# A change to a kernel

A Trainium2 kernel in raw Bass. Each change is traced through the code before it is run; then its result is given, and at the end why.

## The inputs

From the reference program:

~~~python
kernel_name = 'mk_vit_tower_d2_tok_img768_r4_ce2e4a'
~~~

The reference program's inputs, by name, type and shape:

~~~text
x: float32 [64, 3, 128, 128]
L0_tok_W: float32 [192, 3, 16, 16]
L0_tok_b: float32 [192]
L0_tok_alpha_w: float32 []
L0_tok_alpha_a: float32 []
L0_attn_Wq: float32 [192, 192]
L0_attn_bq: float32 [192]
L0_attn_Wk: float32 [192, 192]
L0_attn_bk: float32 [192]
L0_attn_Wv: float32 [192, 192]
L0_attn_bv: float32 [192]
L0_attn_Wo: float32 [192, 192]
L0_attn_bo: float32 [192]
L0_attn_proj: float32 [128, 16]
L0_ffn_ln1_g: float32 [192]
L0_ffn_ln1_b: float32 [192]
L0_ffn_in_proj_w: float32 [576, 192]
L0_ffn_in_proj_b: float32 [576]
L0_ffn_out_proj_w: float32 [192, 192]
L0_ffn_out_proj_b: float32 [192]
L0_ffn_ln2_g: float32 [192]
L0_ffn_ln2_b: float32 [192]
L0_ffn_router_w: float32 [8, 192]
L0_ffn_router_b: float32 [8]
L0_ffn_w1: float32 [8, 192, 768]
L0_ffn_b1: float32 [8, 768]
L0_ffn_w2: float32 [8, 768, 192]
L0_ffn_b2: float32 [8, 192]
L1_attn_norm_weight: float32 [192]
L1_attn_in_proj_weight: float32 [768, 192]
L1_attn_conv_weight: float32 [384, 1, 4]
L1_attn_conv_bias: float32 [384]
L1_attn_x_proj_weight: float32 [33, 384]
L1_attn_dt_proj_weight: float32 [384, 1]
L1_attn_dt_proj_bias: float32 [384]
L1_attn_A_log: float32 [384, 16]
L1_attn_D: float32 [384]
L1_attn_out_norm_weight: float32 [384]
L1_attn_out_proj_weight: float32 [192, 384]
L1_ffn_g1: float32 [192]
L1_ffn_b1: float32 [192]
L1_ffn_g2: float32 [192]
L1_ffn_b2: float32 [192]
L1_ffn_Wr: float32 [192]
L1_ffn_br: float32 []
L1_ffn_Wq: float32 [192, 192]
L1_ffn_bq: float32 [192]
L1_ffn_Wk: float32 [192, 192]
L1_ffn_bk: float32 [192]
L1_ffn_Wv: float32 [192, 192]
L1_ffn_bv: float32 [192]
L1_ffn_Wo: float32 [192, 192]
L1_ffn_bo: float32 [192]
L1_ffn_Wm: float32 [192, 192]
L1_ffn_bm: float32 [192]
L1_ffn_W1: float32 [192, 768]
L1_ffn_bf1: float32 [768]
L1_ffn_W2: float32 [768, 192]
L1_ffn_bf2: float32 [192]
~~~

## The kernel

This version passes the check below. Parts that the changes do not touch are left out, as marked.

~~~python
from contextlib import ExitStack
import concourse.bass as bass
from concourse import mybir
F32 = mybir.dt.float32
BF16 = mybir.dt.bfloat16
ALU = mybir.AluOpType
ACT = mybir.ActivationFunctionType
AX = mybir.AxisListType
P = 128
IMAGES = 64
SEQ = 64
TOKENS = IMAGES * SEQ
D = 192
DC = D // 2
HEADS = 12
DH = D // HEADS
TILES = TOKENS // P
TPG = 4
GROUPS = TILES // TPG
GT = TPG * P
PATCH_K = 3 * 16 * 16
PKC = PATCH_K // P
FEATURES = 128
EXPERTS = 8
FF = 768
# ... lines 26 to 31 stand in the diff
LN_EPS = 1e-5
FEATURE_EPS = 1e-6
POOL_EPS = 1e-6
ROUTED = max(1, int(round(0.15 * SEQ)))
LOG_EXP = "natural_log_exp_and_others"
# ... lines 37 to 43 stand in the diff
    at, out = 0, {}
    for name, n in parts:
        out[name] = (at, n)
        at += n
    return out, at
W97_AT, W97_N = offsets(W97)
ROWS_AT, ROWS_N = offsets(ROWS)
COLS_AT, COLS_N = offsets(COLS)
ROWP_DT, ROWP_BF2, ROWP_BM, ROWP_N = 0, INNER, INNER + D, INNER + 2 * D
class Count:
    def __init__(self, sem, base=0):
        self.sem, self.base, self.n = sem, base, 0
    def inc(self, ins):
        self.n += 1
        return ins.then_inc(self.sem, 1)
    def link(self, eng, ins):
        self.inc(ins)
        eng.wait_ge(self.sem, self.base + self.n)
# ... lines 62 to 74 left out
def make_core(nc, ctx):
    c = Core()
    def sb(name, shape, dt=F32):
        return ctx.enter_context(nc.sbuf_tensor(name, shape, dt))
    c.h = sb("h", [P, TILES, D])
    c.x1 = sb("x1", [P, TILES, D])
    c.w = sb("w97", [DC + 1, 2, W97_N])
    c.cols = sb("cols", [P, COLS_N])
    c.rows = sb("rows", [P, ROWS_N])
    c.rowp = sb("rowp", [1, ROWP_N])
    c.ident = sb("ident", [P, P])
    c.same = sb("same", [P, P])
    c.lower = sb("lower", [P, P])
    c.ones = sb("ones", [P, P])
# ... lines 89 to 95 left out
def col(c, name):
    at, n = COLS_AT[name]
    return c.cols[:, at:at + n]
def tile_view(x, g, j):
    return x[:, bass.ds(g * TPG + j, 1), :].rearrange("p a d -> p (a d)")
def token_stats(nc, dve, c, link, x):
# ... lines 102 to 105 left out
    mean, var, t = c.mv[:, 0, :], c.mv[:, 1, :], c.rstd[:, 0, :]
# ... lines 107 to 112 left out
    link(dve, nc.vector.scalar_tensor_tensor(out=t, in0=t, scalar=0.25, in1=t, op0=ALU.mult, op1=ALU.mult))
    link(dve, nc.vector.tensor_tensor(var, var, t, ALU.add))
def norm_factors_dve(nc, dve, c, link, s_var, s_guess, twice):
    mean, var = c.mv[:, 0, :], c.mv[:, 1, :]
    r, nm, r2, nm2, v, t = (c.rstd[:, i, :] for i in range(6))
    for turn in range(2 if twice else 1):
# ... lines 119 to 130 left out
    link(dve, nc.vector.scalar_tensor_tensor(out=nm, in0=mean, scalar=-1.0, in1=r, op0=ALU.mult, op1=ALU.mult))
    if twice:
        link(dve, nc.vector.tensor_tensor(r2, r2, r, ALU.mult))
        link(dve, nc.vector.scalar_tensor_tensor(out=nm2, in0=mean, scalar=-1.0, in1=r2, op0=ALU.mult, op1=ALU.mult))
def norm_factors_act(nc, act, c, s_var, s_log, s_guess, twice):
    for turn in range(2 if twice else 1):
# ... lines 137 to 140 left out
        nc.scalar.activation(out, out, ACT.Exp, scale=-0.5).then_inc(s_guess, 1)
def factor(c, i, g, j):
    return c.rstd[:, i, bass.ds(g * TPG + j, 1)]
def tokenize(nc, c, patches, w_tok, w97, rows, cols, rowp):
    with Semaphores(nc) as pool, ExitStack() as ctx:
        def sb(name, shape, dt=F32):
            return ctx.enter_context(nc.sbuf_tensor(name, shape, dt))
        def sem(name):
            return pool.new(name)
        NB = 2
        xin = sb("xin", [P, NB, PKC * GT])
# ... lines 152 to 158 left out
        s_x = [sem(f"s_x{b}") for b in range(NB)]
        s_dve, s_scale, s_wq = sem("s_dve0"), sem("s_scale"), sem("s_wq")
        s_rounded, s_quant, s_acc, s_tok = sem("s_rounded"), sem("s_quant"), sem("s_acc"), sem("s_tok")
        s_const, s_masks = sem("s_const"), sem("s_masks")
        block = ctx.enter_context(nc.Block())
# ... lines 164 to 192 left out
        def _(act):
            nc.scalar.preload_act_table_set(LOG_EXP)
            act.wait_ge(s_scale, 1)
            with act.Fori(0, GROUPS // NB) as i:
                for b in range(NB):
                    act.wait_ge(s_x[b], i * 16 + 16)
                    act.wait_ge(s_quant, i * NB + b + 1)
                    nc.scalar.activation(xr[:, b, :], xin[:, b, :], ACT.Copy, bias=ROUND,
                                         scale=sc[:, 1:2]).then_inc(s_rounded, 1)
# ... lines 202 to 242 left out
        def sb(name, shape, dt=F32):
            return ctx.enter_context(nc.sbuf_tensor(name, shape, dt))
        def sem(name):
            return pool.new(name)
        def ps(name, shape):
            return ctx.enter_context(nc.psum_tensor(name, shape, F32))
# ... lines 249 to 253 left out
        xT = sb("xT", [DC + 1, 2, GT])
# ... lines 255 to 268 left out
        s_ld, s_dve, s_var, s_log, s_guess = sem("s_ld"), sem("s_dve1"), sem("s_var"), sem("s_log"), sem("s_guess")
        s_n, s_T, s_xT, s_qk, s_qkT, s_sq = [sem(f"p_{x}") for x in ("n", "T", "xT", "qk", "qkT", "sq")]
# ... lines 271 to 275 left out
        s_out = [sem("p_out0"), sem("p_out1")]
        block = ctx.enter_context(nc.Block())
# ... lines 278 to 292 left out
        def _(gp):
            pass
# ... lines 295 to 370 left out
                def turned(j):
                    act.wait_ge(s_tr, g * TPG + j + 1)
                    nc.scalar.activation(qT[:, 0:8, :].rearrange("p (b s) m -> p b (s m)", b=2), ddq[:, 0:2, :], ACT.Copy,
                                         bias=FEATURE_EPS).then_inc(s_qTa, 1)
# ... lines 375 to 462 left out
        def sb(name, shape, dt=F32):
            return ctx.enter_context(nc.sbuf_tensor(name, shape, dt))
        def sem(name):
            return pool.new(name)
        NB = 2
        cat = sb("cat", [P, NB, TPG, D])
        xT = sb("cT", [DC + 1, 2, 2, GT])
# ... lines 470 to 472 left out
        s_dve, s_T, s_xT0, s_xT1, s_o, s_h, s_one = [sem(f"o_{x}") for x in ("dve", "T", "xT0", "xT1", "o", "h", "one")]
        block = ctx.enter_context(nc.Block())
        rows = scratch.rearrange("(t i) h l d -> t (i h l d)", i=2).rearrange("t (p e) -> p t e", e=D)
        @block.sync
        def _(sp):
            sp.sem_inc(s_T, NB * 2)
            with sp.Fori(0, GROUPS // NB) as i:
                for b in range(NB):
                    sp.wait_ge(s_T, (i * NB + b) * 2 + 2)
                    sp.dma_start(cat[:, b], rows[:, bass.ds((i * NB + b) * TPG, TPG), :]).then_inc(s_in[b], 16)
# ... lines 483 to 505 left out
        def _(act):
            act.wait_ge(s_one, 1)
            with act.Fori(0, GROUPS // NB) as i:
                for b in range(NB):
                    act.wait_ge(s_T, (i * NB + b) * 2 + NB * 2 + 1)
                    nc.scalar.activation(xT[0:DC, b, 0, :], tp[0:DC, b, 0, :], ACT.Copy).then_inc(s_xT0, 1)
# ... lines 512 to 527 left out
def attention(nc, c, names, gain, shift, mixing):
# ... lines 529 to 532 left out
    with Semaphores(nc) as pool, ExitStack() as ctx:
        def sb(name, shape, dt=F32):
            return ctx.enter_context(nc.sbuf_tensor(tag + "_" + name, shape, dt))
        def sem(name):
            return pool.new(tag + "_" + name)
        def ps(name, shape):
            return ctx.enter_context(nc.psum_tensor(tag + "_" + name, shape, F32))
# ... lines 540 to 542 left out
        xT = sb("xT", [DC + 1, 2, GT])
# ... lines 544 to 553 left out
        S, T, F = ps("S", [P, 3, 512]), ps("T", [P, 3, 512]), ps("F", [P, 2, 512])
# ... lines 555 to 560 left out
        s_dve, s_var, s_log, s_guess = [sem(x) for x in ("dve", "var", "log", "guess")]
        s_n, s_T, s_xT, s_q, s_qT, s_kTa, s_kTd, s_v, s_va = [sem(x) for x in ("n", "T", "xT", "q", "qT", "kTa", "kTd", "v", "va")]
        s_S, s_sub, s_exp, s_tr, s_pTa, s_pTd, s_o, s_ao = [sem(x) for x in ("S", "sub", "exp", "tr", "pTa", "pTd", "o", "ao")]
        s_at, s_aTa, s_aTd, s_out, s_h = [sem(x) for x in ("at", "aTa", "aTd", "out", "h")]
        s_pm, s_pms, s_es, s_score, s_tot, s_share, s_sT, s_mixer, s_mix = [
            sem(x) for x in ("pm", "pms", "es", "score", "tot", "share", "sT", "mixer", "mix")]
        block = ctx.enter_context(nc.Block())
        bank = [S[0:DC, 0, :], S[0:DC, 1, :], S[0:DC, 2, :], T[0:DC, 0, :]]
# ... lines 569 to 593 left out
            def turned(g, own, j):
                dve.wait_ge(s_tr, g * TPG + j + 1)
                nc.vector.tensor_scalar(pT[:, 8:12, :].rearrange("p h m -> p (h m)"), T[:, 2, :], 1.0, None,
                                        ALU.mult).then_inc(s_pTd, 1)
# ... lines 598 to 648 left out
                    nc.vector.tensor_scalar(kT[:, 1, r, :], bank[3], col(c, "half")[0:DC, r:r + 1], None,
                                            ALU.mult).then_inc(s_kTd, 1)
# ... lines 651 to 713 left out
        def _(pe):
            with pe.Fori(0, GROUPS) as g:
# ... lines 716 to 749 left out
                for step in range(TPG + 2):
                    if step < TPG:
                        if step >= 1:
                            pe.wait_ge(s_sub, g * TPG + step)
                        for b in range(3):
                            rows = slice(32 * b, 32 * b + 32)
# ... lines 756 to 763 left out
                    if step >= 2:
# ... lines 765 to 773 left out
                        mm.then_inc(s_o, 1)
# ... lines 775 to 796 left out
                            mm.then_inc(s_mix, 1)
                pe.wait_ge(s_aTa, g + 1)
                pe.wait_ge(s_aTd, g + 1)
                for j in range(TPG):
                    o = S[:, j // 2, (j % 2) * D:(j % 2 + 1) * D]
                    nc.tensor.matmul(o, aT[:, 0, j * P:(j + 1) * P], wo[:, 0, :], start=True, stop=False)
                    mm = nc.tensor.matmul(o, aT[0:DC, 1, j * P:(j + 1) * P], wo[0:DC, 1, :], start=False, stop=True)
# ... lines 804 to 810 stand in the diff
        def sem(name):
# ... lines 812 to 873 stand in the diff
                                    ALU.subtract).then_inc(s_z, 1)
            shape = [P, TILES, EXPERTS, EXPERTS]
            other = logit[:, :, :].rearrange("p t (o f) -> p t o f", o=1).broadcast_to(shape)
            this = logit[:, :, :].rearrange("p t (e o) -> p t e o", o=1).broadcast_to(shape)
            c1, c2 = (x[:, :, :].rearrange("p t (e f) -> p t e f", e=EXPERTS) for x in (cmp1, cmp2))
            own.link(dve, nc.vector.tensor_tensor(c1, other, this, ALU.is_gt))
            own.link(dve, nc.vector.tensor_tensor(c2, other, this, ALU.is_equal))
# ... lines 881 to 991 stand in the diff
            return ctx.enter_context(nc.sbuf_tensor("s_" + name, shape, dt))
        def sem(name):
            return pool.new("scan_" + name)
        def ps(name, shape):
            return ctx.enter_context(nc.psum_tensor("s_" + name, shape, F32))
        W = IC * GT
        IMG = GT // SEQ
# ... lines 999 to 1001 left out
        xT = sb("xT", [DC, 2, GT])
# ... lines 1003 to 1011 left out
        A = sb("A", [P, IC * STATES])
        wo = sb("wo", [P, IC * D])
        part = sb("part", [P, 2])
        scale = sb("scale", [P, 4])
        ss, rs, rt = sb("ss", [P, TPG]), sb("rs", [P, TPG]), sb("rt", [P, TPG])
        BC, Y, X = ps("BC", [P, 4, 512]), ps("Y", [P, IC, 512]), ps("X", [P, 512])
        s_dve, s_var, s_log, s_guess = [sem(x) for x in ("dve", "var", "log", "guess")]
        s_part, s_tot, s_alog, s_A = [sem(x) for x in ("part", "tot", "alog", "A")]
        s_n, s_h, s_T, s_xTa, s_xTd, s_in, s_sz, s_conv, s_xc = [sem(x) for x in ("n", "h", "T", "xTa", "xTd", "in", "sz", "conv", "xc")]
        s_dbc, s_dbcs, s_dt, s_pre, s_abs, s_soft, s_u = [sem(x) for x in ("dbc", "dbcs", "dt", "pre", "abs", "soft", "u")]
        s_bc, s_dA, s_scan, s_hc, s_hcu, s_y, s_yg, s_sq, s_out, s_v, s_r0, s_rg = [
            sem(x) for x in ("bc", "dA", "scan", "hc", "hcu", "y", "yg", "sq", "out", "v", "r0", "rg")]
        block = ctx.enter_context(nc.Block())
        win = weight(c, "inproj")
        bank = [BC[:, 0, :], BC[:, 1, :], BC[:, 2, :], BC[:, 3, :], Y[:, 0, :], Y[:, 1, :]]
# ... lines 1027 to 1029 left out
        def _(dve):
# ... lines 1031 to 1057 left out
            with dve.Fori(0, GROUPS) as g:
# ... lines 1059 to 1069 left out
                for i in range(IC):
# ... lines 1071 to 1074 left out
                    for k in range(TAPS):
# ... lines 1076 to 1078 left out
                            own.link(dve, nc.vector.tensor_scalar(out, src, w, col(c, "convb")[:, i:i + 1], ALU.mult, ALU.add))
                        else:
                            ins = nc.vector.scalar_tensor_tensor(out=out, in0=src, scalar=w, in1=out, op0=ALU.mult, op1=ALU.add)
# ... lines 1082 to 1188 left out
                    mm = nc.tensor.matmul(X[0:2 * STATES + 1, :], col(c, "xproj")[:, i * 33:(i + 1) * 33], chunk(xc, i),
                                          start=(i == 0), stop=(i == IC - 1))
# ... lines 1191 to 1229 left out
def feed_forward(nc, c, out):
    with Semaphores(nc) as pool, ExitStack() as ctx:
        def sb(name, shape, dt=F32):
            return ctx.enter_context(nc.sbuf_tensor("f_" + name, shape, dt))
        def sem(name):
            return pool.new("f_" + name)
        def ps(name, shape):
            return ctx.enter_context(nc.psum_tensor("f_" + name, shape, F32))
        n = sb("n", [P, TPG, D])
        xT = sb("xT", [DC, 2, GT])
        hT = sb("hT", [P, FC, GT])
        y = sb("y", [P, TPG, D])
        H, O = ps("H", [P, FC, 512]), ps("O", [P, 2, 512])
        w1, w2, b1 = weight(c, "f1"), col(c, "f2"), col(c, "f1b")
        s_dve, s_var, s_log, s_guess = [sem(x) for x in ("dve", "var", "log", "guess")]
        s_n, s_T, s_xT, s_up, s_gelu, s_o, s_y, s_out = [sem(x) for x in ("n", "T", "xT", "up", "gelu", "o", "y", "out")]
        block = ctx.enter_context(nc.Block())
        rows = out.rearrange("(t p) d -> p t d", p=P)
        @block.sync
        def _(sp):
            sp.sem_inc(s_out, 16)
            with sp.Fori(0, GROUPS) as g:
                sp.wait_ge(s_y, g * TPG + TPG)
                sp.dma_start(rows[:, bass.ds(g * TPG, TPG), :], y[:, :, :]).then_inc(s_out, 16)
            sp.wait_ge(s_out, GROUPS * 16 + 16)
        @block.vector
        def _(dve):
# ... lines 1257 to 1259 left out
            with dve.Fori(0, GROUPS) as g:
                for j in range(TPG):
                    nc.vector.tensor_scalar(n[:, j, :], tile_view(c.x1, g, j), factor(c, 0, g, j), factor(c, 1, g, j),
                                            ALU.mult, ALU.add).then_inc(s_n, 1)
                for cc in range(2):
                    dve.wait_ge(s_T, g * 2 + cc + 1)
                    nc.vector.tensor_scalar(xT[:, cc, :], O[0:DC, cc, :], col(c, "g2")[0:DC, cc:cc + 1],
                                            col(c, "b2")[0:DC, cc:cc + 1], ALU.mult, ALU.add).then_inc(s_xT, 1)
                dve.wait_ge(s_out, g * 16 + 16)
                for j in range(TPG):
                    if j % 2 == 0:
                        dve.wait_ge(s_o, g * 2 + j // 2 + 1)
                    nc.vector.tensor_tensor(y[:, j, :], O[:, j // 2, (j % 2) * D:(j % 2 + 1) * D], tile_view(c.h, g, j),
                                            ALU.add).then_inc(s_y, 1)
        @block.scalar
        def _(act):
            nc.scalar.preload_act_table_set(LOG_EXP)
            norm_factors_act(nc, act, c, s_var, s_log, s_guess, twice=False)
            nc.scalar.preload_act_table(ACT.Gelu)
            with act.Fori(0, GROUPS) as g:
                for f in range(FC):
                    act.wait_ge(s_up, g * FC + f + 1)
                    nc.scalar.activation(hT[:, f, :], H[:, f, :], ACT.Gelu, bias=b1[:, f:f + 1]).then_inc(s_gelu, 1)
        @block.tensor
        def _(pe):
            with pe.Fori(0, GROUPS) as g:
                pe.wait_ge(s_n, g * TPG + TPG)
                for cc in range(2):
                    for j in range(TPG):
                        mm = nc.tensor.transpose(O[0:DC, cc, j * P:(j + 1) * P], n[:, j, cc * DC:(cc + 1) * DC], c.ident[:, :])
                    mm.then_inc(s_T, 1)
                pe.wait_ge(s_xT, g * 2 + 2)
                def down(f):
                    pe.wait_ge(s_gelu, g * FC + f + 1)
                    for j in range(TPG):
                        o = O[:, j // 2, (j % 2) * D:(j % 2 + 1) * D]
                        if f == 0:
                            nc.tensor.matmul(o, c.ones[0:1, :], c.rowp[0:1, ROWP_BF2:ROWP_BF2 + D], start=(j % 2 == 0),
                                             stop=False, skip_group_check=True)
                        mm = nc.tensor.matmul(o, hT[:, f, j * P:(j + 1) * P], w2[:, f * D:(f + 1) * D], start=False,
                                              stop=(f == FC - 1), skip_group_check=True)
                        if f == FC - 1 and j % 2:
                            mm.then_inc(s_o, 1)
                for f in range(FC):
                    for cc in range(2):
                        mm = nc.tensor.matmul(H[:, f, :], w1[0:DC, cc, f * P:(f + 1) * P], xT[:, cc, :], start=(cc == 0),
                                              stop=(cc == 1))
                    mm.then_inc(s_up, 1)
                    if f >= 1:
                        down(f - 1)
# ... lines 1310 to 1326 stand in the diff
            attention(nc, c, ("mq", "mk", "mv", "mo"), "g1", "b1", mixing=True)
            feed_forward(nc, c, out)
            return
        with ExitStack() as c2:
            s_o = c2.enter_context(nc.semaphore("s_o"))
            block = c2.enter_context(nc.Block())
            @block.sync
            def _(sp):
                sp.dma_start(out.rearrange("(t p) d -> p t d", p=P), c.h[:, :, :]).then_inc(s_o, 16)
                sp.wait_ge(s_o, 16)
# ... lines 1337 to 1344 left out
def kernel(**inputs):
# ... lines 1346 to 1349 left out
    patches = a["x"].reshape(GROUPS, IMAGES // GROUPS, 3, 8, 16, 8, 16).transpose(0, 2, 4, 6, 1, 3, 5)
    patches = patches.reshape(GROUPS, PKC, P, GT).transpose(0, 2, 1, 3).reshape(GROUPS, P, PKC * GT)
    w_tok = a["L0_tok_W"].reshape(D, PKC, P).transpose(2, 1, 0).reshape(P, PKC * D)
    qkv, qkvb = a["L0_ffn_in_proj_w"].T, a["L0_ffn_in_proj_b"]
    w97 = {
# ... lines 1355 to 1367 left out
    w97 = np.concatenate([two_chunks(*w97[n], np) for n, _ in W97], axis=2)
    rows = np.concatenate([a["L0_tok_b"], a["L0_tok_alpha_w"].reshape(1), a["L0_tok_alpha_a"].reshape(1)])[None, :]
    def chan(x):
        return x.reshape(IC, P, -1).transpose(1, 0, 2).reshape(P, -1)
    def half(x):
# ... lines 1373 to 1375 left out
    cols = {
# ... lines 1377 to 1381 left out
        "ln1g": half(a["L0_ffn_ln1_g"]), "ln1b": half(a["L0_ffn_ln1_b"]), "ln2g": half(a["L0_ffn_ln2_g"]),
        "ln2b": half(a["L0_ffn_ln2_b"]), "rmsw": half(a["L1_attn_norm_weight"]), "g1": half(a["L1_ffn_g1"]),
        "b1": half(a["L1_ffn_b1"]), "g2": half(a["L1_ffn_g2"]), "b2": half(a["L1_ffn_b2"]),
    }
    headsum = np.zeros((P, 3, 2), np.float32)
    for b in range(3):
        for r in range(2):
            headsum[32 * b + DH * r:32 * b + DH * (r + 1), b, r] = 0.5 / np.sqrt(DH)
# ... lines 1390 to 1405 stand in the diff
    args = [nc.dram_tensor(f"in_{k}", v.shape, F32, kind="ExternalInput").ap() for k, v in arrays.items()]
    out = nc.dram_tensor("out", (TOKENS, D), F32, kind="ExternalOutput").ap()
    program(nc, *args, out)
    r = _run(nc, [{f"in_{k}": v for k, v in arrays.items()}], core_ids=[0])
    return r.results[0]["out"].reshape(IMAGES, SEQ, D)
~~~

## The check

Each version is built for the chip and then run in the instruction-level simulator with its race detector on. The run must end, and the outputs must be finite and agree with the reference within bounds. A version can fail by a data race, a semaphore race, a deadlock, NaN or inf, wrong values, a read of memory that it has not written, or a refusal by the build. The simulator fills memory that was never written with NaN and refuses most reads of bytes that still belong to an earlier tile.

## Change 1, to the kernel above

~~~diff
--- before.py
+++ after.py
@@ -26,6 +26,8 @@
 FC = FF // P
 INNER = 384
 IC = INNER // P
+SLOT = 256
+SLOTS = (TOKENS * 2 + EXPERTS * (SLOT - 1)) // SLOT
 STATES = 16
 TAPS = 4
 ROUND = 12582912.0
@@ -37,7 +39,8 @@
 W97 = [("pq", D), ("pk", D), ("pv", D), ("po", D), ("aq", D), ("ak", D), ("av", D), ("ao", D), ("router", EXPERTS),
        ("mq", D), ("mk", D), ("mv", D + 1), ("mo", D), ("mm", D), ("f1", FF), ("inproj", 2 * INNER)]
 ROWS = [("tok_b", D), ("alpha_w", 1), ("alpha_a", 1)]
-COLS = [("f2", FC * D), ("outproj", IC * D), ("xproj", IC * 33), ("headsum", 6), ("half", 2), ("tri", EXPERTS * EXPERTS), ("f1b", FC), ("conv", IC * TAPS), ("convb", IC),
+COLS = [("f2", FC * D), ("outproj", IC * D), ("xproj", IC * 33), ("headsum", 6), ("half", 2), ("tri", EXPERTS * EXPERTS),
+        ("starts", TOKENS // SLOT), ("slots", SLOTS), ("f1b", FC), ("conv", IC * TAPS), ("convb", IC),
         ("dtb", IC), ("alog", IC * STATES), ("dskip", IC), ("onorm", IC),
         ("ln1g", 2), ("ln1b", 2), ("ln2g", 2), ("ln2b", 2), ("rmsw", 2), ("g1", 2), ("b1", 2), ("g2", 2), ("b2", 2)]
 def offsets(parts):
@@ -804,7 +807,7 @@
                     if j % 2:
                         mm.then_inc(s_out, 1)
                 pe.wait_ge(s_h, (g + 1) * (TPG * 3))
-def experts(nc, c, e1, e2, eb1, eb2):
+def experts(nc, c, e1, e2, eb2, xs, ys):
     with Semaphores(nc) as pool, ExitStack() as ctx:
         def sb(name, shape, dt=F32):
             return ctx.enter_context(nc.sbuf_tensor("e_" + name, shape, dt))
@@ -812,62 +815,128 @@
             return pool.new("e_" + name)
         def ps(name, shape):
             return ctx.enter_context(nc.psum_tensor("e_" + name, shape, F32))
-        n = sb("n", [P, TPG, D])
-        xT = sb("xT", [DC + 1, 2, GT])
-        xall = sb("xall", [DC, 2, TOKENS])
+        NB = 3
+        ST = SLOT // P
+        ZR = 13
+        QUARTERS = 4
+        second = sb("second", [P, TILES, D])
+        room = second[:, :, :].rearrange("p t d -> p (t d)")
+        zero = room[:, 0:ZR * D]
+        n = room[:, ZR * D:(ZR + 2 * TPG) * D].rearrange("p (b j d) -> p b j d", b=2, d=D)
+        cmp1 = room[:, (ZR + 2 * TPG) * D:(ZR + 2 * TPG) * D + TILES * EXPERTS * EXPERTS].rearrange("p (t k) -> p t k", t=TILES)
+        xT = sb("xT", [DC + 1, 2, 2, GT])
         logit = sb("logit", [P, TILES, EXPERTS])
         ex = sb("ex", [P, TILES, EXPERTS])
         top = sb("top", [P, TILES])
-        cmp1 = sb("cmp1", [P, TILES, EXPERTS * EXPERTS])
         cmp2 = sb("cmp2", [P, TILES, EXPERTS * EXPERTS])
-        comb = sb("comb", [P, TILES, EXPERTS])
-        cg = sb("cg", [P, TPG * EXPERTS])
-        cT = sb("cT", [EXPERTS, GT])
-        b2 = sb("b2", [EXPERTS, D])
-        w1 = sb("w1", [DC, 2, 2, FF])
-        w2 = sb("w2", [P, 2, FC, D])
-        b1 = sb("b1", [P, 2, FC])
-        hT = sb("hT", [P, FC, GT])
-        H, O = ps("H", [P, FC, 512]), ps("O", [P, 2, 512])
-        s_w = [sem("w0"), sem("w1")]
-        s_dve, s_var, s_log, s_guess, s_b2 = [sem(x) for x in ("dve", "var", "log", "guess", "b2")]
-        s_n, s_T, s_xT, s_lg, s_x, s_z, s_ex, s_comb = [sem(x) for x in ("n", "T", "xT", "lg", "x", "z", "ex", "comb")]
-        s_cg, s_ct, s_cTs, s_bo, s_bh = [sem(x) for x in ("cg", "ct", "cTs", "bo", "bh")]
-        s_up, s_gelu, s_down, s_o, s_y = [sem(x) for x in ("up", "gelu", "down", "o", "y")]
+        rank = sb("rank", [P, TILES, EXPERTS])
+        pick = sb("pick", [P, 3, TILES, EXPERTS])
+        tmp = sb("tmp", [P, TILES, EXPERTS])
+        total = sb("total", [P, EXPERTS, TILES])
+        inc = sb("inc", [P, EXPERTS, TILES])
+        pos = sb("pos", [P, EXPERTS, TILES])
+        full = sb("full", [P, EXPERTS, TOKENS // SLOT])
+        tiles = sb("tiles", [P, EXPERTS])
+        ends = sb("ends", [P, EXPERTS])
+        base = sb("base", [P, EXPERTS])
+        gate = sb("gate", [P, 2, TILES])
+        place = sb("place", [P, 2, TILES])
+        place32 = sb("place32", [P, 2, TILES], mybir.dt.int32)
+        owner = sb("owner", [1, SLOTS, EXPERTS])
+        owned = sb("owned", [1, SLOTS])
+        owned32 = sb("owned32", [1, SLOTS], mybir.dt.int32)
+        before = sb("before", [P, P])
+        w1 = sb("w1", [DC, NB, 2, FF])
+        w2 = sb("w2", [P, NB, FC * D + FC])
+        b2 = sb("b2", [P, NB, D])
+        xin = sb("xin", [P, NB, ST, D])
+        sT = sb("sT", [DC, NB, 2, SLOT])
+        hT = sb("hT", [P, FC, SLOT])
+        y = sb("y", [P, NB, ST, D])
+        H, T, O = ps("H", [P, FC, 512]), ps("T", [P, 512]), ps("O", [P, 512])
+        s_dve, s_var, s_log, s_guess = [sem(x) for x in ("dve", "var", "log", "guess")]
+        s_zero, s_zeroed, s_before, s_n, s_T, s_xTa, s_xTd = [sem(x) for x in ("zero", "zeroed", "before", "n", "T", "xTa", "xTd")]
+        s_lg, s_z, s_ex, s_pick, s_count, s_place, s_owned = [sem(x) for x in ("lg", "z", "ex", "pick", "count", "place", "owned")]
+        s_sent = sem("sent")
+        s_x, s_w, s_out = [[sem(f"{x}{b}") for b in range(NB)] for x in ("x", "w", "out")]
+        s_turn, s_sT, s_up, s_gelu, s_down, s_y = [sem(x) for x in ("turn", "sT", "up", "gelu", "down", "y")]
+        s_back = [sem(f"back{q}") for q in range(QUARTERS)]
+        s_h = sem("h")
         block = ctx.enter_context(nc.Block())
+        slot_rows = xs.rearrange("(s t p) d -> s p t d", t=ST, p=P)
+        result_rows = ys.rearrange("(s t p) d -> s p t d", t=ST, p=P)
         @block.sync
         def _(sp):
-            sp.dma_start(b2[:, :], eb2).then_inc(s_b2, 16)
-            sp.sem_inc(s_down, GROUPS * FC * 2)
-            with sp.Fori(0, EXPERTS // 2) as ep:
-                for b in range(2):
-                    e = ep * 2 + b
-                    sp.wait_ge(s_down, e * (GROUPS * FC) + GROUPS * FC)
-                    sp.dma_start(w1[:, b], e1[bass.ds(e, 1)].rearrange("a p c f -> p (a c) f")).then_inc(s_w[b], 16)
-                    sp.dma_start(w2[:, b], e2[bass.ds(e, 1)].rearrange("a p c f -> p (a c) f")).then_inc(s_w[b], 16)
-                    sp.dma_start(b1[:, b], eb1[bass.ds(e, 1)].rearrange("a p f -> p (a f)")).then_inc(s_w[b], 16)
-            for b in range(2):
-                sp.wait_ge(s_w[b], EXPERTS // 2 * 48)
+            zero_rows = xs.rearrange("(k p r) d -> k p (r d)", p=P, r=ZR)
+            sp.wait_ge(s_zero, 1)
+            for k in range(SLOTS * ST // ZR):
+                sp.dma_start(zero_rows[k], zero).then_inc(s_zeroed, 16)
+            sp.wait_ge(s_zeroed, SLOTS * ST // ZR * 16)
+            def load(i, b):
+                sp.dma_start(xin[:, b], slot_rows[bass.ds(i, 1)].rearrange("a p t d -> p (a t) d")).then_inc(s_x[b], 16)
+                e = sp.value_load(owned32[0:1, bass.ds(i, 1)], min_val=0, max_val=EXPERTS - 1)
+                sp.dma_start(w1[:, b], e1[bass.ds(e, 1)].rearrange("a p c f -> p (a c) f")).then_inc(s_w[b], 16)
+                sp.dma_start(w2[:, b], e2[bass.ds(e, 1)].rearrange("a p f -> p (a f)")).then_inc(s_w[b], 16)
+                sp.dma_start(b2[:, b], eb2[bass.ds(e, 1)].broadcast_to([P, D])).then_inc(s_w[b], 16)
+            def store(i, b):
+                sp.dma_start(result_rows[bass.ds(i, 1)].rearrange("a p t d -> p (a t) d"), y[:, b]).then_inc(s_out[b], 16)
+            sp.wait_ge(s_owned, 1)
+            sp.wait_ge(s_sent, TILES * 2 * 16)
+            for b in range(NB):
+                load(b, b)
+            with sp.Fori(0, SLOTS // NB - 1) as r:
+                for b in range(NB):
+                    sp.wait_ge(s_y, r * NB + b + 1)
+                    load(r * NB + (b + NB), b)
+                    store(r * NB + b, b)
+            for b in range(NB):
+                sp.wait_ge(s_y, SLOTS - NB + b + 1)
+                sp.dma_start(result_rows[SLOTS - NB + b], y[:, b]).then_inc(s_out[b], 16)
+            for b in range(NB):
+                sp.wait_ge(s_out[b], SLOTS // NB * 16 + 16)
+        @block.gpsimd
+        def _(gp):
+            nc.gpsimd.affine_select(out=before[:, :], in_=c.ones[:, :], compare_op=ALU.is_gt, fill=0.0,
+                                    base=0, pattern=[[1, P]], channel_multiplier=-1).then_inc(s_before, 1)
+            gp.wait_ge(s_zeroed, SLOTS * ST // ZR * 16)
+            gp.wait_ge(s_place, 1)
+            for t in range(TILES):
+                for k in range(2):
+                    nc.gpsimd.indirect_dma_start(xs, bass.IndirectOffsetOnAxis(place32[:, k, t:t + 1], 0),
+                                                 c.x1[:, t, :], None).then_inc(s_sent, 16)
+            gp.wait_ge(s_sent, TILES * 2 * 16)
+            for b in range(NB):
+                gp.wait_ge(s_out[b], SLOTS // NB * 16 + 16)
+            for t in range(TILES):
+                for k in range(2):
+                    nc.gpsimd.indirect_dma_start((second if k else c.x1)[:, t, :], None, ys,
+                                                 bass.IndirectOffsetOnAxis(place32[:, k, t:t + 1], 0)
+                                                 ).then_inc(s_back[t // (TILES // QUARTERS)], 16)
         @block.vector
         def _(dve):
             own = Count(s_dve)
+            nc.vector.memset(zero, 0.0).then_inc(s_zero, 1)
             token_stats(nc, dve, c, own.link, c.x1)
             norm_factors_dve(nc, dve, c, own.link, s_var, s_guess, twice=False)
-            own.link(dve, nc.vector.memset(xT[DC:DC + 1, 0, :], 1.0))
-            with dve.Fori(0, GROUPS) as g:
-                for j in range(TPG):
-                    nc.vector.tensor_scalar(n[:, j, :], tile_view(c.x1, g, j), factor(c, 0, g, j), factor(c, 1, g, j),
-                                            ALU.mult, ALU.add).then_inc(s_n, 1)
-                for cc in range(2):
-                    dve.wait_ge(s_T, g * 2 + cc + 1)
-                    nc.vector.tensor_scalar(xT[0:DC, cc, :], O[0:DC, cc, :], col(c, "ln2g")[0:DC, cc:cc + 1],
-                                            col(c, "ln2b")[0:DC, cc:cc + 1], ALU.mult, ALU.add).then_inc(s_xT, 1)
-                dve.wait_ge(s_xT, g * 2 + 2)
-                nc.vector.tensor_scalar(xall[:, :, bass.ds(g * GT, GT)], xT[0:DC, :, :], 1.0, None, ALU.mult).then_inc(s_x, 1)
-                dve.wait_ge(s_lg, g + 1)
-                nc.vector.tensor_scalar(logit[:, bass.ds(g * TPG, TPG), :].rearrange("p a e -> p (a e)"),
-                                        H[:, 0, 0:TPG * EXPERTS], 1.0, None, ALU.mult).then_inc(s_x, 1)
-                dve.wait_ge(s_x, g * 2 + 2)
+            own.link(dve, nc.vector.memset(xT[DC:DC + 1, :, 0, :], 1.0))
+            with dve.Fori(0, GROUPS // 2) as i:
+                for b in range(2):
+                    g = i * 2 + b
+                    for j in range(TPG):
+                        nc.vector.tensor_scalar(n[:, b, j, :], tile_view(c.x1, g, j), factor(c, 0, g, j), factor(c, 1, g, j),
+                                                ALU.mult, ALU.add).then_inc(s_n, 1)
+                for b in range(2):
+                    g = i * 2 + b
+                    dve.wait_ge(s_n, (g + 1) * TPG)
+                    for j in range(TPG):
+                        nc.vector.tensor_scalar(tile_view(c.x1, g, j), n[:, b, j, :], 1.0, None, ALU.mult)
+                    dve.wait_ge(s_T, g * 2 + 2)
+                    nc.vector.tensor_scalar(xT[0:DC, b, 1, :], H[0:DC, 2 * b + 1, :], col(c, "ln2g")[0:DC, 1:2],
+                                            col(c, "ln2b")[0:DC, 1:2], ALU.mult, ALU.add).then_inc(s_xTd, 1)
+                dve.wait_ge(s_xTd, i * 2 + 2)
+            dve.wait_ge(s_lg, GROUPS)
+            own.link(dve, nc.vector.tensor_scalar(logit[:, :, :].rearrange("p t e -> p (t e)"), O[:, 0:TILES * EXPERTS], 1.0,
+                                                  None, ALU.mult))
             own.link(dve, nc.vector.tensor_reduce(top[:, :], logit[:, :, :], AX.X, ALU.max))
             nc.vector.tensor_tensor(ex[:, :, :], logit[:, :, :],
                                     top[:, :].rearrange("p (t o) -> p t o", o=1).broadcast_to([P, TILES, EXPERTS]),
@@ -881,111 +950,173 @@
             tri = col(c, "tri").rearrange("p (o k) -> p o k", o=1).broadcast_to([P, TILES, EXPERTS * EXPERTS])
             own.link(dve, nc.vector.tensor_tensor(cmp2[:, :, :], cmp2[:, :, :], tri, ALU.mult))
             own.link(dve, nc.vector.tensor_tensor(cmp1[:, :, :], cmp1[:, :, :], cmp2[:, :, :], ALU.add))
-            own.link(dve, nc.vector.tensor_reduce(comb[:, :, :], c1, AX.X, ALU.add))
+            own.link(dve, nc.vector.tensor_reduce(rank[:, :, :], c1, AX.X, ALU.add))
+            first, later, both = (pick[:, k] for k in range(3))
+            own.link(dve, nc.vector.tensor_scalar(first, rank[:, :, :], 0.5, None, ALU.is_lt))
+            own.link(dve, nc.vector.tensor_scalar(both, rank[:, :, :], 1.5, None, ALU.is_lt))
+            dve.sem_inc(s_pick, 1)
+            own.link(dve, nc.vector.tensor_tensor(later, both, first, ALU.subtract))
+            own.link(dve, nc.vector.memset(pos[:, :, :], 1.0))
+            own.link(dve, nc.vector.memset(pos[:, :, 0:1], 0.0))
+            def te(x):
+                return x[:, :, :].rearrange("p e t -> p t e")
+            def over(x, n):
+                return x[:, :].rearrange("p (e o) -> p e o", o=1).broadcast_to([P, EXPERTS, n])
+            def per_tile(x):
+                return x.rearrange("p (t e) -> p t e", e=EXPERTS)
+            dve.wait_ge(s_count, 1)
+            own.link(dve, nc.vector.tensor_scalar(te(total), per_tile(H[:, 1, 0:TILES * EXPERTS]), 1.0, None, ALU.mult))
+            own.link(dve, nc.vector.tensor_tensor_scan(inc[:, :, :].rearrange("p e t -> p (e t)"),
+                                                       pos[:, :, :].rearrange("p e t -> p (e t)"),
+                                                       total[:, :, :].rearrange("p e t -> p (e t)"), 0.0, ALU.mult, ALU.add))
+            starts = col(c, "starts").rearrange("p (o k) -> p o k", o=1).broadcast_to([P, EXPERTS, TOKENS // SLOT])
+            own.link(dve, nc.vector.tensor_tensor(full[:, :, :], inc[:, :, TILES - 1:TILES].broadcast_to(
+                [P, EXPERTS, TOKENS // SLOT]), starts, ALU.is_gt))
+            own.link(dve, nc.vector.tensor_reduce(tiles[:, :], full[:, :, :], AX.X, ALU.add))
+            own.link(dve, nc.vector.tensor_tensor_scan(ends[:, :], c.ones[:, 0:EXPERTS], tiles[:, :], 0.0, ALU.mult, ALU.add))
+            slots = col(c, "slots")[0:1, :].rearrange("p (s o) -> p s o", o=1).broadcast_to([1, SLOTS, EXPERTS])
+            own.link(dve, nc.vector.tensor_tensor(owner[:, :, :], slots, ends[0:1, :].rearrange("p (o e) -> p o e", o=1)
+                                                  .broadcast_to([1, SLOTS, EXPERTS]), ALU.is_ge))
+            own.link(dve, nc.vector.tensor_reduce(owned[:, :], owner[:, :, :], AX.X, ALU.add))
+            own.link(dve, nc.vector.tensor_scalar(owned32[:, :], owned[:, :], EXPERTS - 1.0, None, ALU.min))
+            dve.sem_inc(s_owned, 1)
+            own.link(dve, nc.vector.tensor_tensor(base[:, :], ends[:, :], tiles[:, :], ALU.subtract))
+            own.link(dve, nc.vector.tensor_scalar(base[:, :], base[:, :], float(SLOT), None, ALU.mult))
+            own.link(dve, nc.vector.tensor_tensor(pos[:, :, :], inc[:, :, :], total[:, :, :], ALU.subtract))
+            own.link(dve, nc.vector.tensor_tensor(pos[:, :, :], pos[:, :, :], over(base, TILES), ALU.add))
+            own.link(dve, nc.vector.tensor_tensor(te(pos), te(pos), per_tile(H[:, 0, 0:TILES * EXPERTS]), ALU.add))
+            for k in range(2):
+                own.link(dve, nc.vector.tensor_tensor(tmp[:, :, :], te(pos), pick[:, k], ALU.mult))
+                own.link(dve, nc.vector.tensor_reduce(place[:, k], tmp[:, :, :], AX.X, ALU.add))
+            own.link(dve, nc.vector.tensor_scalar(place32[:, :, :], place[:, :, :], 1.0, None, ALU.mult))
+            dve.sem_inc(s_place, 1)
             dve.wait_ge(s_ex, 1)
-            own.link(dve, nc.vector.scalar_tensor_tensor(out=comb[:, :, :], in0=comb[:, :, :], scalar=1.5, in1=ex[:, :, :],
-                                                         op0=ALU.is_lt, op1=ALU.mult))
-            own.link(dve, nc.vector.tensor_reduce(top[:, :], comb[:, :, :], AX.X, ALU.add))
+            for k in range(2):
+                own.link(dve, nc.vector.tensor_tensor(tmp[:, :, :], ex[:, :, :], pick[:, k], ALU.mult))
+                own.link(dve, nc.vector.tensor_reduce(gate[:, k], tmp[:, :, :], AX.X, ALU.add))
+            own.link(dve, nc.vector.tensor_tensor(top[:, :], gate[:, 0], gate[:, 1], ALU.add))
             own.link(dve, nc.vector.reciprocal(top[:, :], top[:, :]))
-            own.link(dve, nc.vector.tensor_tensor(comb[:, :, :], comb[:, :, :],
-                                                  top[:, :].rearrange("p (t o) -> p t o", o=1).broadcast_to([P, TILES, EXPERTS]),
-                                                  ALU.mult))
-            with dve.Fori(0, GROUPS) as g:
-                nc.vector.tensor_scalar(cg[:, :], comb[:, bass.ds(g * TPG, TPG), :].rearrange("p a e -> p (a e)"), 1.0, None,
-                                        ALU.mult).then_inc(s_cg, 1)
-                dve.wait_ge(s_ct, g + 1)
-                nc.vector.tensor_scalar(cT[:, :], H[0:EXPERTS, 0, :], 1.0, None, ALU.mult).then_inc(s_cTs, 1)
-                for j in range(TPG):
-                    if j % 2 == 0:
-                        dve.wait_ge(s_bo, g * 2 + j // 2 + 1)
-                    nc.vector.tensor_tensor(tile_view(c.h, g, j), O[:, j // 2, (j % 2) * D:(j % 2 + 1) * D],
-                                            tile_view(c.h, g, j), ALU.add).then_inc(s_bh, 1)
-            dve.wait_ge(s_bh, TILES)
-            dve.sem_inc(s_y, TPG)
-            with dve.Fori(0, EXPERTS) as e:
-                with dve.Fori(0, GROUPS) as g:
-                    it = e * GROUPS + g
-                    for j in range(TPG):
-                        if j == 0:
-                            dve.wait_ge(s_o, it + 1)
-                        if j == 2:
-                            dve.wait_ge(s_down, (it + 1) * FC + GROUPS * FC * 2)
-                        nc.vector.scalar_tensor_tensor(
-                            out=tile_view(c.h, g, j), in0=O[:, j // 2, (j % 2) * D:(j % 2 + 1) * D],
-                            scalar=comb[:, bass.ds(g * TPG + j, 1), bass.ds(e, 1)].rearrange("p a o -> p (a o)"),
-                            in1=tile_view(c.h, g, j), op0=ALU.mult, op1=ALU.add).then_inc(s_y, 1)
-                    dve.wait_ge(s_y, it * TPG + TPG * 2)
+            for k in range(2):
+                own.link(dve, nc.vector.tensor_tensor(gate[:, k], gate[:, k], top[:, :], ALU.mult))
+            def turned(i, b):
+                dve.wait_ge(s_turn, i + 1)
+                for cc in range(2):
+                    nc.vector.tensor_scalar(sT[:, b, cc, :], T[0:DC, cc * SLOT:(cc + 1) * SLOT], col(c, "ln2g")[0:DC, cc:cc + 1],
+                                            col(c, "ln2b")[0:DC, cc:cc + 1], ALU.mult, ALU.add).then_inc(s_sT, 1)
+            turned(0, 0)
+            for b in range(NB):
+                dve.sem_inc(s_out[b], 16)
+            def finish(i, b, round_):
+                dve.wait_ge(s_w[b], (round_ + 1) * 48)
+                dve.wait_ge(s_down, (i + 2) * FC)
+                dve.wait_ge(s_out[b], round_ * 16 + 16)
+                nc.vector.tensor_tensor(y[:, b], O[:, 0:ST * D].rearrange("p (t d) -> p t d", t=ST),
+                                        b2[:, b:b + 1, :].broadcast_to([P, ST, D]), ALU.add).then_inc(s_y, 1)
+            with dve.Fori(0, SLOTS // NB - 1) as r:
+                for b in range(NB):
+                    turned(r * NB + (b + 1), (b + 1) % NB)
+                    finish(r * NB + b, b, r)
+            for b in range(NB):
+                if b + 1 < NB:
+                    turned(SLOTS - NB + b + 1, b + 1)
+                finish(SLOTS - NB + b, b, SLOTS // NB - 1)
+            for q in range(QUARTERS):
+                dve.wait_ge(s_back[q], TILES // QUARTERS * 2 * 16)
+                for k in range(2):
+                    src = second if k else c.x1
+                    with dve.Fori(q * (TILES // QUARTERS), (q + 1) * (TILES // QUARTERS)) as t:
+                        here = c.h[:, bass.ds(t, 1), :].rearrange("p a d -> p (a d)")
+                        nc.vector.scalar_tensor_tensor(out=here, in0=src[:, bass.ds(t, 1), :].rearrange("p a d -> p (a d)"),
+                                                       scalar=gate[:, k, bass.ds(t, 1)], in1=here, op0=ALU.mult,
+                                                       op1=ALU.add).then_inc(s_h, 1)
+                    dve.wait_ge(s_h, (q * 2 + k + 1) * (TILES // QUARTERS))
         @block.scalar
         def _(act):
             nc.scalar.preload_act_table_set(LOG_EXP)
             norm_factors_act(nc, act, c, s_var, s_log, s_guess, twice=False)
+            with act.Fori(0, GROUPS // 2) as i:
+                for b in range(2):
+                    act.wait_ge(s_T, i * 4 + 2 * b + 1)
+                    nc.scalar.activation(xT[0:DC, b, 0, :], H[0:DC, 2 * b, :], ACT.Identity, scale=col(c, "ln2g")[0:DC, 0:1],
+                                         bias=col(c, "ln2b")[0:DC, 0:1]).then_inc(s_xTa, 1)
             act.wait_ge(s_z, 1)
             nc.scalar.activation(ex[:, :, :], ex[:, :, :], ACT.Exp).then_inc(s_ex, 1)
             nc.scalar.preload_act_table(ACT.Gelu)
-            with act.Fori(0, EXPERTS // 2) as ep:
-                for b in range(2):
-                    act.wait_ge(s_w[b], ep * 48 + 48)
-                    with act.Fori(0, GROUPS) as g:
-                        it = (ep * 2 + b) * GROUPS + g
-                        for f in range(FC):
-                            act.wait_ge(s_up, it * FC + f + 1)
-                            act.wait_ge(s_down, it * FC + f + 1 + (GROUPS * 2 - 1) * FC)
-                            nc.scalar.activation(hT[:, f, :], H[:, f, :], ACT.Gelu, bias=b1[:, b, f:f + 1]).then_inc(s_gelu, 1)
+            act.sem_inc(s_down, FC)
+            with act.Fori(0, SLOTS // NB) as r:
+                for b in range(NB):
+                    i = r * NB + b
+                    act.wait_ge(s_w[b], (r + 1) * 48)
+                    for f in range(FC):
+                        act.wait_ge(s_up, i * FC + f + 1)
+                        act.wait_ge(s_down, i * FC + f + 1)
+                        nc.scalar.activation(hT[:, f, :], H[:, f, 0:SLOT], ACT.Gelu,
+                                             bias=w2[:, b, FC * D + f:FC * D + f + 1]).then_inc(s_gelu, 1)
         @block.tensor
         def _(pe):
             router = weight(c, "router")
-            with pe.Fori(0, GROUPS) as g:
-                pe.wait_ge(s_n, g * TPG + TPG)
+            with pe.Fori(0, GROUPS // 2) as i:
+                for b in range(2):
+                    pe.wait_ge(s_n, (i * 2 + b) * TPG + TPG)
+                    for cc in range(2):
+                        for j in range(TPG):
+                            mm = nc.tensor.transpose(H[0:DC, 2 * b + cc, j * P:(j + 1) * P],
+                                                     n[:, b, j, cc * DC:(cc + 1) * DC], c.ident[:, :])
+                        mm.then_inc(s_T, 1)
+                for b in range(2):
+                    g = i * 2 + b
+                    pe.wait_ge(s_xTa, g + 1)
+                    pe.wait_ge(s_xTd, g + 1)
+                    for j in range(TPG):
+                        o = O[:, bass.ds((g * TPG + j) * EXPERTS, EXPERTS)]
+                        nc.tensor.matmul(o, xT[:, b, 0, j * P:(j + 1) * P], router[:, 0, :], start=True, stop=False)
+                        mm = nc.tensor.matmul(o, xT[0:DC, b, 1, j * P:(j + 1) * P], router[0:DC, 1, :], start=False, stop=True)
+                    mm.then_inc(s_lg, 1)
+            pe.wait_ge(s_before, 1)
+            pe.wait_ge(s_pick, 1)
+            both = pick[:, 2].rearrange("p t e -> p (t e)")
+            nc.tensor.matmul(H[:, 0, 0:TILES * EXPERTS], before[:, :], both, start=True, stop=True)
+            nc.tensor.matmul(H[:, 1, 0:TILES * EXPERTS], c.ones[:, :], both, start=True, stop=True).then_inc(s_count, 1)
+            pe.wait_ge(s_place, 1)
+            def turn(i, b, round_):
+                pe.wait_ge(s_x[b], (round_ + 1) * 16)
+                if b or not (isinstance(round_, int) and round_ == 0):
+                    pe.wait_ge(s_sT, i * 2)
                 for cc in range(2):
-                    for j in range(TPG):
-                        mm = nc.tensor.transpose(O[0:DC, cc, j * P:(j + 1) * P], n[:, j, cc * DC:(cc + 1) * DC], c.ident[:, :])
-                    mm.then_inc(s_T, 1)
-                pe.wait_ge(s_xT, g * 2 + 2)
-                for j in range(TPG):
-                    o = H[:, 0, j * EXPERTS:(j + 1) * EXPERTS]
-                    nc.tensor.matmul(o, xT[:, 0, j * P:(j + 1) * P], router[:, 0, :], start=True, stop=False)
-                    mm = nc.tensor.matmul(o, xT[0:DC, 1, j * P:(j + 1) * P], router[0:DC, 1, :], start=False, stop=True)
-                mm.then_inc(s_lg, 1)
-                pe.wait_ge(s_x, g * 2 + 2)
-            pe.wait_ge(s_b2, 16)
-            with pe.Fori(0, GROUPS) as g:
-                pe.wait_ge(s_cg, g + 1)
-                for j in range(TPG):
-                    mm = nc.tensor.transpose(H[0:EXPERTS, 0, j * P:(j + 1) * P], cg[:, j * EXPERTS:(j + 1) * EXPERTS],
-                                             c.ident[:, :])
-                mm.then_inc(s_ct, 1)
-                pe.wait_ge(s_cTs, g + 1)
-                for j in range(TPG):
-                    mm = nc.tensor.matmul(O[:, j // 2, (j % 2) * D:(j % 2 + 1) * D], cT[:, j * P:(j + 1) * P], b2[:, :],
-                                          start=True, stop=True)
-                    if j % 2:
-                        mm.then_inc(s_bo, 1)
-                pe.wait_ge(s_bh, g * TPG + TPG)
-            with pe.Fori(0, EXPERTS // 2) as ep:
-                for b in range(2):
-                    with pe.Fori(0, GROUPS) as g:
-                        it = (ep * 2 + b) * GROUPS + g
-                        pe.wait_ge(s_w[b], ep * 48 + 48)
-                        def down(f):
-                            pe.wait_ge(s_gelu, it * FC + f + 1)
-                            if f == 0:
-                                pe.wait_ge(s_y, it * TPG + TPG)
-                            for j in range(TPG):
-                                mm = nc.tensor.matmul(O[:, j // 2, (j % 2) * D:(j % 2 + 1) * D],
-                                                      hT[:, f, j * P:(j + 1) * P], w2[:, b, f, :],
-                                                      start=(f == 0 and j % 2 == 0), stop=(f == FC - 1),
-                                                      skip_group_check=True)
-                                if f == FC - 1 and j == 1:
-                                    mm.then_inc(s_o, 1)
-                            mm.then_inc(s_down, 1)
-                        for f in range(FC):
-                            for cc in range(2):
-                                mm = nc.tensor.matmul(H[:, f, :], w1[:, b, cc, f * P:(f + 1) * P],
-                                                      xall[:, cc, bass.ds(g * GT, GT)], start=(cc == 0), stop=(cc == 1))
-                            mm.then_inc(s_up, 1)
-                            if f >= 1:
-                                down(f - 1)
-                        down(FC - 1)
+                    for t in range(ST):
+                        mm = nc.tensor.transpose(T[0:DC, cc * SLOT + t * P:cc * SLOT + (t + 1) * P],
+                                                 xin[:, b, t, cc * DC:(cc + 1) * DC], c.ident[:, :])
+                mm.then_inc(s_turn, 1)
+            def slot_tile(i, b, round_, last=False):
+                pe.wait_ge(s_w[b], (round_ + 1) * 48)
+                pe.wait_ge(s_sT, i * 2 + 2)
+                def down(f):
+                    pe.wait_ge(s_gelu, i * FC + f + 1)
+                    if f == 0 and (b or not isinstance(round_, int) or round_ > 0):
+                        pe.wait_ge(s_y, i)
+                    for t in range(ST):
+                        mm = nc.tensor.matmul(O[:, t * D:(t + 1) * D], hT[:, f, t * P:(t + 1) * P],
+                                              w2[:, b, f * D:(f + 1) * D], start=(f == 0 and t == 0), stop=(f == FC - 1),
+                                              skip_group_check=True)
+                    mm.then_inc(s_down, 1)
+                for f in range(FC):
+                    for cc in range(2):
+                        mm = nc.tensor.matmul(H[:, f, 0:SLOT], w1[:, b, cc, f * P:(f + 1) * P], sT[:, b, cc, :],
+                                              start=(cc == 0), stop=(cc == 1))
+                    mm.then_inc(s_up, 1)
+                    if f == FC - 2 and not last:
+                        turn(i + 1, (b + 1) % NB, round_ + (b + 1) // NB)
+                    if f >= 1:
+                        down(f - 1)
+                down(FC - 1)
+            turn(0, 0, 0)
+            for b in range(NB):
+                slot_tile(b, b, 0)
+            with pe.Fori(1, SLOTS // NB - 1) as r:
+                for b in range(NB):
+                    slot_tile(r * NB + b, b, r)
+            for b in range(NB):
+                slot_tile(SLOTS - NB + b, b, SLOTS // NB - 1, last=(b == NB - 1))
 def scan_block(nc, c):
     with Semaphores(nc) as pool, ExitStack() as ctx:
         def sb(name, shape, dt=F32):
@@ -1310,17 +1441,18 @@
                 down(FC - 1)
                 pe.wait_ge(s_y, g * TPG + TPG)
 STOP = 99
-def program(nc, patches, w_tok, w97, rows, cols, proj, e1, e2, eb1, eb2, extra, out):
+def program(nc, patches, w_tok, w97, rows, cols, proj, e1, e2, eb2, extra, out):
     with ExitStack() as ctx:
         c = make_core(nc, ctx)
         scratch = nc.dram_tensor("attention", (IMAGES, HEADS, SEQ, DH), F32, kind="Internal").ap()
+        xs, ys = (nc.dram_tensor(x, (SLOTS * SLOT, D), F32, kind="Internal").ap() for x in ("expert_rows", "expert_results"))
         tokenize(nc, c, patches, w_tok, w97, rows, cols, extra)
         if STOP > 0:
             performer(nc, c, proj, scratch)
             performer_out(nc, c, scratch)
         if STOP > 1:
             attention(nc, c, ("aq", "ak", "av", "ao"), "ln1g", "ln1b", mixing=False)
-            experts(nc, c, e1, e2, eb1, eb2)
+            experts(nc, c, e1, e2, eb2, xs, ys)
         if STOP > 2:
             scan_block(nc, c)
         if STOP > 3:
@@ -1390,16 +1522,18 @@
     cols["headsum"] = headsum.reshape(P, 6)
     cols["half"] = np.tile(np.repeat(np.eye(2, dtype=np.float32), DH, axis=0), (4, 1))
     cols["tri"] = np.tile(np.tril(np.ones((EXPERTS, EXPERTS), np.float32), -1).reshape(1, -1), (P, 1))
+    cols["starts"] = np.tile(np.arange(TOKENS // SLOT, dtype=np.float32) * SLOT, (P, 1))
+    cols["slots"] = np.tile(np.arange(SLOTS, dtype=np.float32), (P, 1))
     cols = np.concatenate([cols[n] for n, _ in COLS], axis=1)
     proj = np.zeros((3, 2, DH, 2, FEATURES), np.float32)
     for r in range(2):
         proj[:, r, :, r, :] = a["L0_attn_proj"].T
     proj = proj.reshape(DC, 2 * FEATURES)
     e1 = a["L0_ffn_w1"].reshape(EXPERTS, 2, DC, FF).transpose(0, 2, 1, 3)
-    e2 = a["L0_ffn_w2"].reshape(EXPERTS, FC, P, D).transpose(0, 2, 1, 3)
+    e2 = a["L0_ffn_w2"].reshape(EXPERTS, FC, P, D).transpose(0, 2, 1, 3).reshape(EXPERTS, P, FC * D)
+    e2 = np.concatenate([e2, a["L0_ffn_b1"].reshape(EXPERTS, FC, P).transpose(0, 2, 1)], axis=2)
     extra = np.concatenate([a["L1_attn_dt_proj_weight"].reshape(-1), a["L1_ffn_bf2"], a["L1_ffn_bm"]])[None, :]
-    eb1 = a["L0_ffn_b1"].reshape(EXPERTS, FC, P).transpose(0, 2, 1)
-    arrays = dict(patches=patches, w_tok=w_tok, w97=w97, rows=rows, cols=cols, proj=proj, e1=e1, e2=e2, eb1=eb1,
+    arrays = dict(patches=patches, w_tok=w_tok, w97=w97, rows=rows, cols=cols, proj=proj, e1=e1, e2=e2,
                   eb2=a["L0_ffn_b2"], extra=extra)
     arrays = {k: np.ascontiguousarray(v) for k, v in arrays.items()}
     nc = _bacc.Bacc("TRN2", target_bir_lowering=False, num_devices=1)
~~~

### Trace

1. Hunks in order.
- Constants: SLOT = 256, SLOTS = (8192 + 8·255)//256 = 10232//256 = 39. COLS gains "starts" (16) and "slots" (39).
- `experts` is rewritten. Routing ranks the experts, scatters rows to DRAM `xs`, runs 39 slot tiles through w1/w2, and gathers from `ys`. New buffers include `second`, `pick`, `place32`, `owned32`, and `w1/w2/b2/xin/sT/y` with NB = 3. PSUM: H takes 6 banks, T 1, O 1.
- `program` adds `xs` and `ys`. The host appends b1 to e2, so each row has 1152 + 6 = 1158 values, and drops eb1.

2. Capacity of the slots. The sum of ceil(n_e/256) is at most floor(10232/256) = 39, so every expert fits. 39 = 13·3 slots divide by NB. SLOTS·ST = 78 = 6·13, and 6·128·13 = 9984 = 39·256 rows, so six zeroing DMAs cover all of `xs`.

3. `second` holds 32·192 = 6144 floats. zero takes 2496, n 1536 and cmp1 2048, 6080 in all, with no overlap.

4. SBUF in bytes per partition. Core: h and x1 49152; w97 2·4041·4 = 32328; cols 2050·4 = 8200; rows 776; rowp 3072; four masks 2048; mv and rstd about 1024. That is 96600, without what else the omitted lines 89 to 95 hold.
Experts: second 24576; xT 8192; logit, ex, top 2176; cmp2 8192; rank, pick, tmp 5120; total, inc, pos 3072; full 512; tiles, ends, base 96; gate and places 768; owner and owned 1560; before 512; w1 18432; w2 13896; b2 2304; xin 4608; sT 6144; hT 6144; y 4608. That is 110912.
The printed sum is 207512 against about 208 KiB, leaving about 5,300 for omitted buffers and padding. The printed names suggest only small statistics there, but the lines are unseen. PSUM is exactly 8 banks.

5. Router loop, trip i = 0. DVE writes n[0], n[1], giving s_n = 8. PE waits for 4 and then 8, and writes H banks 0,1 then 2,3, taking s_T to 4. ACT waits `i * 4 + 2 * b + 1` = 1, 3 for banks 0, 2. DVE waits `g * 2 + 2` = 2, 4 for banks 1, 3. Can trip 1 overwrite n or H too early? DVE passed s_T = 4, so the n reads by PE are over. PE passed s_xTa and s_xTd at g+1 for both halves before its next transposes. The last trip, i = 3, ends with s_T = 16 and s_lg = 8, which matches `dve.wait_ge(s_lg, GROUPS)`.
xT reuse: ACT and DVE write it after the next trip's s_T. Those transposes follow the router matmuls on PE, and the Trainium skill's TensorE page says matmuls start and complete in program order.

6. x1 is overwritten with n by DVE instructions that carry no increment. Is the write ordered before the scatter? The read of x1 finished at `dve.wait_ge(s_n, (g + 1) * TPG)`. The writes precede the xTd instructions and many linked operations on the strict-FIFO VectorE, and only then `dve.sem_inc(s_place, 1)`, for which GpSimd waits. The closing `dve.wait_ge(s_xTd, i * 2 + 2)` also covers DVE's own reads of n.

7. Logits lie in O at columns 0 to 255. Each 8-column pair uses start then stop before the next pair starts, so a later clear of bits leaves finished data alone. The column bias comes through the ones row xT[96], memset for both b.

8. Ranking. `before[k,p]` keeps 1 where p - k > 0, so the matmul counts earlier partitions. `c.ones` gives totals on all partitions. pos is the 1/0 mask that resets the scan at each expert, and is reused only after the linked scan. ends is cumulative, and owner counts `slot >= ends`, capped at 7, which stays inside value_load's range. place = offset of the expert + earlier tiles + earlier partitions, so rows are unique. H[:,0] is read before s_place, and PE waits for s_place before it writes H again. Each of these VectorE operations has at most one PSUM input.

9. DRAM traffic. SP zeroes after s_zero. GpSimd waits s_zeroed ≥ 96 and s_place, then scatters 64 DMAs, so s_sent = 1024. SP waits 1024 before reading `xs`. Several DMAs share these semaphores, but each wait asks for the whole total. Do unordered scatters collide with each other? Their indices are disjoint by step 8. How the detector represents an indirect destination is not printed.

10. Slot pipeline, i = 0. turn(0) waits s_x[0] ≥ 16. DVE turned(0) gives s_sT = 2, and slot_tile(0) waits 2. ACT waits s_down ≥ f+1; its own pre-increment of 6 passes it. PE at f = 4 issues turn(1), which waits s_sT ≥ 2, already met, and s_x[1]. DVE turned(1) then finish(0) waits `(i + 2) * FC` = 12 = 6 + 6, and s_out[0] ≥ 16 from its own sem_inc.
SP then sees s_y = 1 and loads slot 3 into buffer 0.

11. Middle, i = 4 (r = 1, b = 1). ACT waits s_down ≥ 24+f+1, which means tile 3's down(f) has finished, so hT is free. down(0) waits s_y ≥ 4, so O has been drained. H[f] is rewritten only after tile 3's downs waited for its gelus. s_w[1] ≥ 96 and s_out[1] ≥ 32 (initial 16 plus the store of slot 1). Buffer 1 reload happened after s_y ≥ 2, which implies w1, w2, xin and b2 readers were done through s_down and finish itself. sT[b] reuse: turn(i) follows tile i-3's ups on PE. T reuse: `pe.wait_ge(s_sT, i * 2)`.
Is there a cycle? turn(i+1) needs load(i+1), which needs finish(i-2), already past. No cycle results.

12. End. PE's Fori covers r = 1..11, and trip 11, b = 2 issues turn(36, 0, 12). DVE's r = 11 runs turned(36). The static tail handles 36 to 38, and `last` suppresses a 40th turn. s_out[b] ends at 13·16 + 16 = 224 = `SLOTS // NB * 16 + 16`. Initial DVE increments precede finish(0), and hence any store, so no wait can be met by the wrong increment.

13. Gather. It starts after s_sent and all s_out, so x1, zero, n and cmp1 have no readers left. s_back[q] reaches 8·2·16 = 256, as waited. c.h gets the k = 0 and k = 1 adds, separated by waits on s_h of 8, 16, up to 64. The gates are normalised by their sum, as in the removed code.

14. Removed waits: among others, s_b2, s_bo, s_bh and the old s_x went with the blocks they guarded. The ACT bias w2[:, b, 1152+f] rides on the same wait. Whether scan_block reads the clobbered x1 lies in omitted lines.

15. Weighing. No printed line breaks. The riskiest access is the gather into `second` and x1, closed by `gp.wait_ge(s_sent, ...)`, the s_out waits and s_place. Remaining doubts are the SBUF margin and the treatment of indirect writes. A pass is forecast.

Verdict before the run: it passes the check (chance of passing: 76 in 100).

### Result

The version passed the check.

## Why change 1 passed

A near version failed with a data race:

~~~text
PsumBankConflict: PSUM bank conflict (core 0): DVE READ(e_O) and the earlier PE WRITE(e_O) both use PSUM bank 7, partitions 0-31, and nothing orders them: the earlier instruction is PE instruction #4640 and engine DVE is only synchronized with PE instructions through #4634.
Prior Instruction I-3717 :  PE Matmult out=[dt.float32@e_O_set+192:[[512, 128], [1, 192]]] in=[dt.float32@e_w2_set+768:[[3474, 128], [1, 192]], dt.float32@e_hT_set+1152:[[1536, 128], [1, 128]]] start_tensor_calc=False stop_tensor_calc=False tile_size=(128, 128) tile_position=(0, 0)  update:S[e_down]++1
[cut]
~~~

From that version to this one:

~~~diff
--- before.py
+++ after.py
@@ -1009,5 +1009,5 @@
             def finish(i, b, round_):
                 dve.wait_ge(s_w[b], (round_ + 1) * 48)
-                dve.wait_ge(s_down, (i + 1) * FC)
+                dve.wait_ge(s_down, (i + 2) * FC)
                 dve.wait_ge(s_out[b], round_ * 16 + 16)
                 nc.vector.tensor_tensor(y[:, b], O[:, 0:ST * D].rearrange("p (t d) -> p t d", t=ST),
@@ -1441,5 +1441,5 @@
                 down(FC - 1)
                 pe.wait_ge(s_y, g * TPG + TPG)
-STOP = 2
+STOP = 99
 def program(nc, patches, w_tok, w97, rows, cols, proj, e1, e2, eb2, extra, out):
     with ExitStack() as ctx:
~~~

The place easiest to break is the drain of O. DVE's `finish` reads `O[:, 0:ST * D]`, while six `down` calls per slot accumulate there on PE. ACT also uses `s_down` and seeds it with `act.sem_inc(s_down, FC)`, so 6 of the count belongs to no matmul. After slot i the count is (i + 2)·6. `dve.wait_ge(s_down, (i + 2) * FC)` therefore waits for the last accumulation.

The near version waited for (i + 1)·6, one slot short. For slot 0 the seed alone meets that. DVE was then tied to PE only through other waits, likely `dve.wait_ge(s_turn, i + 1)` for slot 1's transposes, issued at f = 4.

The message fits. Offset 768 in w2 is 4·192, 1152 in hT is 4·256 + 128, and 192 in O is t = 1: the second matmul of `down(4)` on buffer 0. Counting matmuls and transposes alone, down(3), the f = 5 ups and down(4) are six after the last transpose, from #4634 to #4640. That the slot is 0 is likely; the message does not name it.

The rule is in the message, and the Trainium skill's PSUM page agrees: PE and DVE may not use one bank and quadrant unordered. The other direction is held by `pe.wait_ge(s_y, i)` before `down(0)`.

On a chip. No chip run of this version is shown, and a pass in the simulator leaves that open.

The trace in hindsight. Step 10 decided it: `finish(0)` waits for 12, the seed of 6 plus slot 0's six downs, which is exactly what the near version lacked. Step 11 closes the reverse direction with s_y ≥ 4 before slot 4's first down. Step 15 ranked the gather as riskiest, although the near failure lay in the drain of O. The pass settles step 4's doubt about unseen buffers (about 5,300 bytes left by the printed sum) and, for the simulator only, step 9's about indirect writes in the checker and step 14's about omitted readers of x1. Those three rested on left-out lines or unprinted checker behaviour.

To carry over. When a semaphore is seeded so that one engine's first waits pass, recompute every other engine's threshold on it with the seed included, above all the wait before a PSUM accumulator is read.
